# A change to a kernel

A Trainium2 kernel in raw Bass. Each change is traced through the code before it is run; then its result is given, and at the end why.

## The inputs

From the reference program:

~~~python
kernel_name = 'mk_decoder_preln_d4_seqx_r8_66ca7a'
~~~

The reference program's inputs, by name, type and shape:

~~~text
x: float32 [1, 1024, 128]
ctx_1024: float32 [1, 6404, 128]
mask_SxS_bc0: bool [1024, 1024]
mask_BxSxS2_if1: int32 [1, 1024, 6404]
mask_BxS2_bk0: bool [1, 6404]
mask_BxS2_if0: int32 [1, 6404]
L0_attn_Wq: float32 [128, 128]
L0_attn_Wk: float32 [32, 128]
L0_attn_Wv: float32 [32, 128]
L0_attn_Wp: float32 [128, 128]
L0_attn_q_gain: float32 [16]
L0_xattn_Wq: float32 [128, 128]
L0_xattn_Wk: float32 [128, 128]
L0_xattn_Wv: float32 [128, 128]
L0_xattn_hist_W: float32 [128, 256]
L0_xattn_hist_b: float32 [256]
L0_xattn_hist_ln_g: float32 [256]
L0_xattn_hist_ln_b: float32 [256]
L0_xattn_ctx_W1: float32 [256, 64]
L0_xattn_ctx_b1: float32 [64]
L0_xattn_ctx_W2: float32 [64, 1]
L0_xattn_ctx_b2: float32 [1]
L0_xattn_kg_W1: float32 [256, 128]
L0_xattn_kg_b1: float32 [128]
L0_xattn_kg_ln_g: float32 [128]
L0_xattn_kg_ln_b: float32 [128]
L0_xattn_kg_W2: float32 [128, 144]
L0_xattn_kg_b2: float32 [144]
L0_xattn_proj_W: float32 [128, 128]
L0_xattn_proj_b: float32 [128]
L0_ffn_Wg: float32 [128, 8]
L0_ffn_W1: float32 [8, 128, 256]
L0_ffn_W2: float32 [8, 256, 128]
L1_attn_time_decay: float32 [128]
L1_attn_time_first: float32 [128]
L1_attn_time_mix_k: float32 [1, 1, 128]
L1_attn_time_mix_v: float32 [1, 1, 128]
L1_attn_time_mix_r: float32 [1, 1, 128]
L1_attn_W_key: float32 [128, 128]
L1_attn_W_value: float32 [128, 128]
L1_attn_W_receptance: float32 [128, 128]
L1_attn_W_output: float32 [128, 128]
L1_xattn_Wq: float32 [128, 128]
L1_xattn_Wk: float32 [128, 128]
L1_xattn_Wv: float32 [128, 128]
L1_xattn_Wo: float32 [128, 128]
L1_xattn_bo: float32 [128]
L1_ffn_W1: float32 [128, 512]
L1_ffn_b1: float32 [512]
L1_ffn_W2: float32 [512, 128]
L1_ffn_b2: float32 [128]
L2_attn_w_qkv: float32 [384, 128]
L2_attn_w_out: float32 [128, 128]
L2_attn_b_out: float32 [128]
L2_attn_proj: float32 [8, 16, 128]
L2_xattn_q_w: float32 [128, 128]
L2_xattn_q_b: float32 [128]
L2_xattn_kv_w: float32 [128, 256]
L2_xattn_kv_b: float32 [256]
L2_xattn_proj_w: float32 [128, 128]
L2_xattn_proj_b: float32 [128]
L2_ffn_gate_w: bfloat16 [32, 128]
L2_ffn_bias: float32 [32]
L2_ffn_W1: bfloat16 [32, 128, 64]
L2_ffn_W3: bfloat16 [32, 128, 64]
L2_ffn_W2: bfloat16 [32, 64, 128]
L2_ffn_sw1: bfloat16 [64, 128]
L2_ffn_sw3: bfloat16 [64, 128]
L2_ffn_sw2: bfloat16 [128, 64]
L3_attn_Wq: float32 [4, 128, 128]
L3_attn_Wk: float32 [4, 128, 128]
L3_attn_Wv: float32 [4, 128, 128]
L3_attn_Wg: float32 [4, 128, 128]
L3_attn_Wo: float32 [4, 128, 128]
L3_attn_W1: float32 [4, 128, 256]
L3_attn_W2: float32 [4, 256, 128]
L3_attn_ln_scale: float32 [128]
L3_attn_ln_bias: float32 [128]
L3_attn_gn_scale: float32 [4, 128]
L3_attn_gn_bias: float32 [4, 128]
L3_xattn_Wk: float32 [128, 128]
L3_xattn_bk: float32 [128]
L3_xattn_Wv: float32 [128, 128]
L3_xattn_bv: float32 [128]
L3_xattn_Wq: float32 [128, 128]
L3_xattn_bq: float32 [128]
L3_xattn_Woff: float32 [80, 128]
L3_xattn_boff: float32 [80]
L3_xattn_Wo: float32 [128, 128]
L3_xattn_bo: float32 [128]
L3_ffn_W1: float32 [8, 128, 512]
L3_ffn_b1: float32 [8, 512]
L3_ffn_W2: float32 [8, 512, 128]
L3_ffn_b2: float32 [8, 128]
~~~

## The kernel

This version passes the check below. Parts that the changes do not touch are left out, as marked.

~~~python
from contextlib import ExitStack
import concourse.bass as bass
from concourse import mybir
P = 128
T = 1024
NT = T // P
D = 128
H = 16
HD = D // H
S = 6404
KT = (S + P - 1) // P
SP = KT * P
BANK = 512
# ... lines 14 to 16 left out
AX = mybir.AxisListType
# ... lines 18 to 25 left out
class InOrder:
    def __init__(self, eng, sem, base=0):
        self.eng, self.sem, self.base, self.n = eng, sem, base, 0
    def step(self, ins):
        ins.then_inc(self.sem, 1)
        self.n += 1
        self.eng.wait_ge(self.sem, self.base + self.n)
class Stage:
# ... lines 34 to 42 left out
    def sb(self, name, shape, dt=F32):
        return self.ctx.enter_context(self.nc.sbuf_tensor(self.unique(name), shape, dt))
    def sem(self, name):
        sem = self.nc.alloc_semaphore(self.unique(name))
        Stage.used.append(sem)
# ... lines 48 to 68 left out
    def sb(self, name, shape, dt=F32):
        return self.ctx.enter_context(self.nc.sbuf_tensor(name, shape, dt))
# ... lines 71 to 75 left out
def setup(k, need):
# ... lines 77 to 81 left out
    with Stage(nc) as s:
# ... lines 83 to 111 left out
        def _(dve):
# ... lines 113 to 115 left out
            nc.vector.tensor_scalar(k.lower[:], k.ident[:], LOWER, None, ALU.mult).then_inc(zeroed, 1)
# ... lines 117 to 139 left out
        both = s.sb("both", [P, NT, 2])
# ... lines 141 to 204 left out
def row(k, name, n, at=0):
    return k.dram[name][at:at + n].partition_broadcast(P)
def project(k, srcT, tiles, w, n, dst, bias=None, act=None):
    nc = k.nc
    per = BANK // n
# ... lines 210 to 355 left out
def choice_ffn(k):
    nc, dr = k.nc, k.dram
    E, F = 8, 256
    FC = F // P
    CAP = T // E
    with Stage(nc) as s:
# ... lines 362 to 368 left out
        with Stage(nc) as g:
# ... lines 370 to 377 left out
            shifted = g.sem("shifted")
# ... lines 379 to 400 left out
            def _(act):
                act.wait_ge(shifted, 1)
                nc.scalar.activation(probs[:], cand[:], ACT.Exp).then_inc(powers, 1)
            @block.vector
            def _(dve):
# ... lines 406 to 409 left out
                nc.vector.tensor_tensor(cand[:], lg, bc(red[:], [P, NT, E]), ALU.subtract).then_inc(shifted, 1)
# ... lines 411 to 442 left out
def time_mix_average(k, mixed):
    nc, dr = k.nc, k.dram
    with Stage(nc) as s:
# ... lines 446 to 492 left out
        def _(dve):
# ... lines 494 to 515 left out
            nc.vector.tensor_tensor(new[:], kk, m[:, 1:T + 1], ALU.subtract).then_inc(to_power, 1)
# ... lines 517 to 519 left out
            nc.vector.tensor_tensor(c2[:], uk[:], top[:], ALU.subtract).then_inc(to_power, 1)
# ... lines 521 to 534 left out
def linear_attention(k):
    nc, dr = k.nc, k.dram
    HH, HW = 8, 16
    with Stage(nc) as s:
# ... lines 539 to 542 left out
        same = s.sb("same", [P, P])
# ... lines 544 to 573 left out
        with Stage(nc) as g:
# ... lines 575 to 586 left out
            sums = g.sem("sums")
# ... lines 588 to 590 left out
            def _(pe):
                for h in range(HH):
# ... lines 593 to 613 left out
                    last.then_inc(sums, 1)
# ... lines 615 to 620 left out
            def _(dve):
# ... lines 622 to 624 left out
                for h in range(HH):
# ... lines 626 to 634 left out
                    if h >= 1:
                        dve.wait_ge(sums, h)
# ... lines 637 to 643 left out
                    dve.wait_ge(sums, h + 1)
# ... lines 645 to 652 left out
def routed_ffn(k):
    nc, dr = k.nc, k.dram
    E, F, TOP = 32, 64, 4
    PLACES = 2 * (2 * 256) * TOP // E
    PAIRS = E // 2
    with Stage(nc) as s:
# ... lines 659 to 663 left out
        with Stage(nc) as g:
            raw = g.sb("raw", [P, 3, E * F], BF16)
            before = g.sb("before", [P, P])
# ... lines 667 to 672 left out
            keys = g.sb("keys", [P, NT, E])
# ... lines 674 to 743 left out
        with Stage(nc) as g:
# ... lines 745 to 755 left out
            def _(pe):
# ... lines 757 to 770 left out
                def down_product(q):
                    pe.wait_ge(hid_ready, q + 1)
                    for t in range(NT):
                        m = P if q < PAIRS else F
                        w = wc[:, q, :] if q < PAIRS else k.wT["L2_ffn_sw2"][:]
                        last = nc.tensor.matmul(k.ps[:, 6 + t // 4, (t % 4) * P:(t % 4 + 1) * P],
                                                hid[0:m, q % 2, t * P:(t + 1) * P], w, start=(q == 0 and t % 4 == 0), stop=(q == PAIRS),
                                                skip_group_check=True)
# ... lines 779 to 812 left out
ONE = PARTS * HD
SHIFT = ONE + 1
ROWS = SHIFT + 3
SLOT = 64
# ... lines 817 to 820 left out
PAIRS = H // 2
def attend(k, tiles, q, keys, values, out, key_mask=None, mask8=None, causal=False):
# ... lines 823 to 826 left out
    NC, NG = len(chunks), len(kgroups)
    def span(t, c):
        lo, hi = chunks[c]
# ... lines 830 to 838 left out
    def before(p, a, b):
# ... lines 840 to 842 left out
    def items_of(p, par):
        first, last = isinstance(p, int) and p == 0, isinstance(p, int) and p == PAIRS - 1
# ... lines 845 to 848 left out
    def phases(eng, phase, straight=False):
# ... lines 850 to 858 left out
    with Stage(nc) as s:
        kstack = s.sb("kstack", [P, tiles, 2, SLOT], BF16)
        qstack = s.sb("qstack", [P, 2, NT, 2, SLOT], BF16)
        kturned = s.sb("kturned", [P, 2, n_keys], BF16)
        qturned = s.sb("qturned", [P, 2, T], BF16)
        vstack = s.sb("vstack", [P, 2, tiles, 2, HD + 1])
        left = s.sb("left", [P, max(tiles, NT), 2, HD])
        probs = s.sb("probs", [P, 4, T])
        maxima = s.sb("maxima", [P, 2 * NT, NC])
# ... lines 868 to 870 left out
        sums = s.sb("sums", [P, BANK])
        inverse = s.sb("inverse", [P, 2 * NT])
        junk = s.sb("junk", [P, 4, BANK], BF16)
# ... lines 874 to 880 left out
        ring_free = s.sem("ring_free")
        dve_order = s.sem("dve_order")
        shift_ready = s.sem("shift_ready")
        scores_filled = s.sem("scores_filled")
# ... lines 885 to 888 left out
        def ring(j):
            return 5 + j % 3
# ... lines 891 to 893 left out
        def split(e, o, src, stack, first, second, third, last_step=None):
# ... lines 895 to 907 left out
        def stacks(eng, e, o, pp, par):
# ... lines 909 to 914 left out
            eng.wait_ge(stacks_ready, pp + 1)
        @block.gpsimd
        def _(pool):
            pool.wait_ge(cleared, N_CLEAR)
            def value_stack(pp, par):
                src = values[:, :, 16 * pp:16 * pp + 16].rearrange("p t (a d) -> p t a d", a=2)
                nc.gpsimd.tensor_copy(vstack[:, par, :, :, 0:HD], src).then_inc(values_ready, 1)
# ... lines 922 to 928 left out
            for pp in range(2, PAIRS):
                pool.wait_ge(ring_filled, before(pp - 2, G, 1) + NG)
# ... lines 931 to 934 left out
        def _(pe):
            def ring_item(item, pp, par, base, j):
                bank = ring(j)
                pe.wait_ge(ring_free, base + max(j - 2, 0)) if not (isinstance(base, int) and base + max(j - 2, 0) == 0) else None
# ... lines 939 to 951 left out
                elif item[0] == "chunk":
                    _, a, t, c = item
                    if (a, t, c) == (0, 0, 0):
                        pe.wait_ge(ring_free, base + j)
                    lo, hi = span(t, c)
                    rows = slice(a * SLOT, a * SLOT + SHIFT)
# ... lines 958 to 964 left out
            def scores(p, par, n):
# ... lines 966 to 968 left out
                rows = slice(a * SLOT, a * SLOT + ROWS)
# ... lines 970 to 982 left out
                last.then_inc(scores_filled, 1)
            def weigh(p, par, t):
# ... lines 985 to 989 left out
                for a in range(2):
                    for b in range(2):
                        at = 32 * (2 * a + b)
# ... lines 993 to 1001 left out
            def phase(p, par):
# ... lines 1003 to 1006 left out
                at, third = 0, 0
                def some_items():
# ... lines 1009 to 1013 left out
                    at = upto
                for t in range(tiles):
# ... lines 1016 to 1025 left out
                    if not more and not last_phase:
                        pe.wait_ge(ring_free, base + len(items))
# ... lines 1028 to 1030 left out
            pe.wait_ge(ring_free, G)
# ... lines 1032 to 1036 left out
        def _(act):
            def phase(p, par):
                first = isinstance(p, int) and p == 0
                for n in range(2 * tiles):
                    act.wait_ge(scores_filled, 2 * tiles * p + n + 1)
# ... lines 1042 to 1044 left out
                    nc.scalar.activation(probs[:, (2 * tiles * par + n) % 4, q0:], score_buffer(n)[:, q0:], ACT.Exp,
                                         scale=(1.0 if mask8 is None else 1.0 / STEP8)).then_inc(probs_ready, 1)
                act.wait_ge(unit_done, tiles * (p + 1))
                if not first:
                    act.wait_ge(ring_filled, before(p, G, 1) + sums_place(p) + 1)
                for j in range(4):
                    nc.scalar.copy(sums[32 * j:32 * j + HD + 1, :], k.ps[32 * j:32 * j + HD + 1, 4, :]).then_inc(sums_taken, 1)
            phases(act, phase)
        @block.vector
        def _(dve):
            def ring_item(o, item, pp, par, base, j):
# ... lines 1056 to 1063 left out
                elif item[0] == "chunk":
                    _, a, t, c = item
                    lo, hi = span(t, c)
# ... lines 1067 to 1069 left out
                    else:
                        if j >= 4:
                            dve.wait_ge(ring_free, base + j - 3)
# ... lines 1073 to 1084 left out
                last.then_inc(ring_free, 1)
                if item == prepare[-2]:
                    dve.wait_ge(ring_free, base + j + 1)
# ... lines 1088 to 1106 left out
            nc.vector.memset(vstack[:], 1.0).then_inc(cleared, 1)
            nc.vector.memset(sums[:], 0.0).then_inc(cleared, 1)
            dve.wait_ge(cleared, 4)
            nc.vector.memset(kstack[:, :, :, SHIFT:ROWS], 1.0).then_inc(cleared, 1)
# ... lines 1111 to 1115 left out
            if causal:
                nc.vector.memset(maxima[:], -3.0e38).then_inc(no_maxima, 1)
# ... lines 1118 to 1129 left out
            phases(dve, phase, mask8 is not None)
            p = PAIRS - 1
            ring_item(InOrder(dve, dve_order, before(p, PREP, 2) + 2), ("sums",), p, 1, before(p, G, 1) + 1, 0)
def context_turned(k, s):
# ... lines 1134 to 1137 left out
    with Stage(nc) as g:
        rows = g.sb("rows", [P, KT, D])
# ... lines 1140 to 1146 left out
        def _(sp):
            sp.wait_ge(zeroed, 1)
            sp.dma_start(rows[0:rest, full, :], k.dram["ctx_1024"][0, full * P:S]).then_inc(loaded[3], 16)
            for i in range(3):
                sp.dma_start(rows[:, cuts[i]:cuts[i + 1], :],
                             k.dram["ctx_1024"][0, cuts[i] * P:cuts[i + 1] * P].rearrange("(t p) d -> p t d", p=P)).then_inc(loaded[i], 16)
        @block.tensor
        def _(pe):
            for i, ts in enumerate(groups):
# ... lines 1156 to 1162 left out
                for j, t in enumerate(ts):
                    last = nc.tensor.transpose(k.ps[:, i % NBANK, j * P:(j + 1) * P], rows[:, t, :], k.ident[:])
                last.then_inc(turned, 1)
        @block.vector
        def _(dve):
            nc.vector.memset(rows[:, full, :], 0.0).then_inc(zeroed, 1)
# ... lines 1169 to 1189 left out
def context_sides(k, ctxT, wk, wv, bk, bv):
    nc = k.nc
    groups = [range(a, min(a + 4, KT)) for a in range(0, KT, 4)]
    with Stage(nc) as s:
# ... lines 1194 to 1223 left out
        def _(act):
            for g, ts in enumerate(groups):
# ... lines 1226 to 1230 left out
                nc.scalar.activation(whole[:, g % 3, 0:n], k.ps[:, g % 3, 0:n], ACT.Identity,
                                     bias=0.0 if bk is None else bk).then_inc(whole_ready, 1)
                nc.scalar.activation(parts[:, g % 3, 0, 0:n], k.ps[:, g % 3, 0:n], ACT.Identity,
                                     bias=0.0 if bk is None else bk).then_inc(high_ready, 1)
        @block.vector
        def _(dve):
            dve.wait_ge(ones_set, 1)
            for g, ts in enumerate(groups):
# ... lines 1239 to 1243 left out
                nc.vector.tensor_tensor(rest[:, g % 3, 0:n], whole[:, g % 3, 0:n], parts[:, g % 3, 0, 0:n], ALU.subtract).then_inc(rest_ready, 1)
# ... lines 1245 to 1249 left out
                if bv is None:
# ... lines 1251 to 1255 left out
        def _(pool):
            nc.gpsimd.memset(vall[:, :, :, HD:HD + 1], 1.0).then_inc(ones_set, 1)
            for g, ts in enumerate(groups):
                n = len(ts) * P
                pool.wait_ge(mid_ready, g + 1)
                nc.gpsimd.tensor_tensor(rest[:, g % 3, 0:n], rest[:, g % 3, 0:n], parts[:, g % 3, 1, 0:n], ALU.subtract).then_inc(rest_done, 1)
# ... lines 1262 to 1264 left out
        def _(sp):
# ... lines 1266 to 1271 left out
            sp.dma_start(k.values_dram.rearrange("p h t d -> p (h t d)"), vall[:].rearrange("p h t d -> p (h t d)")).then_inc(values_stored, 16)
# ... lines 1273 to 1275 left out
def end_row(k, masked):
    nc, dr = k.nc, k.dram
    full, rest = S // P, S % P
    with Stage(nc) as s:
        ends = s.sb("ends", [KT, P])
        lost = s.sb("lost", [KT, P], mybir.dt.uint8)
# ... lines 1282 to 1288 left out
        def _(dve):
            nc.vector.memset(lost[:], 0).then_inc(zeroed, 1)
            dve.wait_ge(zeroed, 1)
            dve.wait_ge(loaded, 48 if masked is not None else 16)
            nc.vector.scalar_tensor_tensor(out=ends16[:], in0=lost[:], scalar=MINUS_INF, in1=ends[:], op0=ALU.mult, op1=ALU.min).then_inc(done, 1)
        @block.sync
        def _(sp):
            sp.dma_start(ends[:], dr["c_end_rows"]).then_inc(loaded, 16)
            if masked is not None:
                sp.wait_ge(zeroed, 1)
                sp.dma_start(lost[0:full, :], masked[0, 0:full * P].rearrange("(t n) -> t n", n=P)).then_inc(loaded, 16)
                sp.dma_start(lost[full:KT, 0:rest], masked[0:1, full * P:S]).then_inc(loaded, 16)
            sp.wait_ge(done, 1)
            sp.dma_start(k.ends_dram, ends16[:]).then_inc(stored, 16)
            sp.wait_ge(stored, 16)
HALVES = 2 * PAIRS
CHUNKS = [(a, min(a + BANK, SP)) for a in range(0, SP, BANK)]
# ... lines 1306 to 1313 stand in the diff
    for h in range(1, HALVES):
        queue.append([("piece", h, i) for i in range(LEAD, n)])
        if h + 1 < HALVES:
            queue[h] += ([("queries", (h + 1) // 2)] if h % 2 else []) + [("piece", h + 1, i) for i in range(LEAD)]
        queue[h].append(("shifted", h))
    out = list(queue[0])
    late = {}
    for h in range(HALVES):
        for i in range(WEIGHS):
            late.setdefault(h * KT + min(2 * i + lag, KT - 2 + lag), []).append(("weigh", h, i))
        late.setdefault((h + 1) * KT + lag + 2, []).append(("sums", h))
# ... lines 1325 to 1332 left out
            out += late.pop(h * KT + t, []) + spread[cut[2]:cut[3]]
    for u in sorted(late):
        out += late[u]
    return out
def cross(k, q, out, mask8=None, maskT=None):
    nc = k.nc
# ... lines 1339 to 1348 stand in the diff
        qturned = s.sb("qturned", [P, 2, T], BF16)
# ... lines 1350 to 1356 stand in the diff
        inverse = s.sb("inverse", [P, 4, 2])
        junk = s.sb("junk", [P, 2, 2 * BANK], BF16)
        fold = s.sb("fold", [P, 2 * (HD + 1)])
        cleared = s.sem("cleared")
        fold_loaded = s.sem("fold_loaded")
        ends_loaded = s.sem("ends_loaded")
        keys_loaded = [s.sem(f"keys_loaded{i}") for i in range(2)]
        values_loaded = [s.sem(f"values_loaded{i}") for i in range(2)]
# ... lines 1365 to 1367 left out
        ring_free = [s.sem(f"ring_free{i}") for i in range(2)]
        dve_order = s.sem("dve_order")
        shift_ready = s.sem("shift_ready")
        scores_filled = s.sem("scores_filled")
        probs_ready = s.sem("probs_ready")
        weighed = s.sem("weighed")
        sums_taken = s.sem("sums_taken")
        block = s.block()
        def ring(e):
# ... lines 1377 to 1383 stand in the diff
        def _(sp):
            sp.dma_start(fold[:], k.dram["c_fold"]).then_inc(fold_loaded, 16)
            sp.wait_ge(cleared, 5)
            for p in range(PAIRS):
                par = p % 2
                if p >= 2:
                    sp.wait_ge(weighed, WEIGHS * (2 * p - 2))
                for a in range(2):
                    row0 = 16 * p + 8 * a
                    for slot, part in enumerate((0, 0, 0, 1, 1, 2)):
                        at = a * SLOT + slot * HD
                        sp.dma_start(kturned[at:at + HD, par, :], k.keys_dram[part, row0:row0 + HD, :]).then_inc(keys_loaded[par], 16)
# ... lines 1396 to 1403 stand in the diff
            def stack(p):
                par = p % 2
                if p >= 2:
                    pool.wait_ge(ring_filled, ring_at["shifted", 2 * p - 3] + 1)
                src = q[:, :, 16 * p:16 * p + 16].rearrange("p t (a d) -> p t a d", a=2)
                def slot(i):
                    return qstack[:, par, :, :, i * HD:(i + 1) * HD]
                o.step(nc.gpsimd.tensor_copy(slot(0), src))
                o.step(nc.gpsimd.tensor_tensor(left[:], src, slot(0), ALU.subtract))
                o.step(nc.gpsimd.tensor_copy(slot(1), left[:]))
                o.step(nc.gpsimd.tensor_tensor(left[:], left[:], slot(1), ALU.subtract))
# ... lines 1415 to 1419 left out
            pool.wait_ge(cleared, 5)
            for p in range(PAIRS):
                stack(p)
        @block.tensor
        def _(pe):
            def piece(e):
# ... lines 1426 to 1443 stand in the diff
                p = e[1]
                pe.wait_ge(stack_ready, p + 1)
                ring_wait(pe, e)
                for t in range(NT):
                    last = nc.tensor.transpose(ring(e)[:, 0:BANK].bitcast(BF16)[:, t * P:(t + 1) * P],
                                               qstack[:, p % 2, t].rearrange("p a r -> p (a r)"), k.ident16[:])
                last.then_inc(ring_filled, 1)
            def shifted(e):
# ... lines 1452 to 1455 left out
                for m in range(4):
                    last = nc.tensor.transpose(ring(e)[:, 0:BANK].bitcast(BF16)[:, m * P:(m + 1) * P],
                                               qstack[:, p % 2, 4 * b + m].rearrange("p a r -> p (a r)"), k.ident16[:])
                last.then_inc(ring_filled, 1)
            def score(e):
                _, h, t, a = e
                p, b = divmod(h, 2)
                par, v = p % 2, 2 * (h * KT + t) + a
                if maskT is not None and a == 0:
# ... lines 1465 to 1486 stand in the diff
                for t in ts:
                    for a in range(2):
                        at = 32 * (2 * a + t % 2)
                        last = nc.tensor.matmul(k.ps[at:at + HD + 1, 3, :], vstack[:, p % 2, a, t, :],
                                                probs[:, (h * KT + t) % slots, a, :],
                                                start=(t < 2), stop=(t >= KT - 2), skip_group_check=True)
                last.then_inc(weighed, 1)
            def add_up(e):
# ... lines 1495 to 1498 left out
                for m in range(4):
                    last = nc.tensor.matmul(ring(e)[:, m * 32:m * 32 + 2 * (HD + 1)], sums[:, h % 2, m * P:(m + 1) * P], fold[:],
# ... lines 1501 to 1503 left out
            for e in steps:
                if e[0] == "piece":
                    piece(e)
                elif e[0] == "queries":
                    queries(e)
                elif e[0] == "shifted":
                    shifted(e)
# ... lines 1511 to 1517 left out
        def _(act):
            for e in steps:
                if e[0] == "score":
                    _, h, t, a = e
                    u = h * KT + t
                    act.wait_ge(scores_filled, 2 * u + a + 1)
                    if a == 0 and u >= slots:
                        act.wait_ge(weighed, weighs_with(u - slots))
                    nc.scalar.activation(probs[:, u % slots, a, :], k.ps[:, (2 * u + a) % 3, :], ACT.Exp,
                                         scale=(1.0 if maskT is None else 1.0 / STEP8)).then_inc(probs_ready, 1)
                elif e[0] == "queries":
                    act.wait_ge(ring_filled, ring_at[e] + 1)
                    nc.scalar.copy(qturned[:, e[1] % 2, :], ring(e)[:, 0:BANK].bitcast(BF16)).then_inc(ring_free[ring_at[e] % 2], 1)
                elif e[0] == "shifted":
                    p, b = divmod(e[1], 2)
                    act.wait_ge(ring_filled, ring_at[e] + 1)
                    nc.scalar.copy(qturned[:, p % 2, b * BANK:(b + 1) * BANK],
                                   ring(e)[:, 0:BANK].bitcast(BF16)[:, 0:BANK]).then_inc(ring_free[ring_at[e] % 2], 1)
                elif e[0] == "weigh" and e[2] == WEIGHS - 1:
                    h = e[1]
                    act.wait_ge(weighed, WEIGHS * (h + 1))
                    if h >= 2:
                        act.wait_ge(ring_filled, ring_at["sums", h - 2] + 1)
                    nc.scalar.copy(sums[:, h % 2, :], k.ps[:, 3, :]).then_inc(sums_taken, 1)
        @block.vector
        def _(dve):
            o = InOrder(dve, dve_order)
# ... lines 1545 to 1565 stand in the diff
                o.step(nc.vector.tensor_reduce(shift[:], maxima[:, b], AX.X, ALU.max, negate=True))
                parts = [qstack[:, p % 2, 4 * b:4 * b + 4, :, SHIFT + i].rearrange("p t a -> p a t") for i in range(3)]
                whole = shift[:].rearrange("p (a t) -> p a t", a=2)
                rest = shift_left[:].rearrange("p (a t) -> p a t", a=2)
                o.step(nc.vector.tensor_copy(parts[0], whole))
                o.step(nc.vector.tensor_tensor(rest, whole, parts[0], ALU.subtract))
                o.step(nc.vector.tensor_copy(parts[1], rest))
                o.step(nc.vector.tensor_tensor(rest, rest, parts[1], ALU.subtract))
                nc.vector.tensor_copy(parts[2], rest).then_inc(shift_ready, 1)
            def finish(e):
# ... lines 1576 to 1583 stand in the diff
                                        acc[:, :, :, 0:HD], bc(inverse[:], [P, 4, 2, HD]), ALU.mult).then_inc(ring_free[ring_at[e] % 2], 1)
            nc.vector.memset(kturned[:], 1.0).then_inc(cleared, 1)
            nc.vector.memset(qstack[:], 0.0).then_inc(cleared, 1)
            nc.vector.memset(maxima[:], -3.0e38).then_inc(cleared, 1)
            nc.vector.memset(k.ps[:, 3, :], 0.0).then_inc(cleared, 1)
            dve.wait_ge(cleared, 4)
            nc.vector.memset(qstack[:, :, :, :, ONE:ONE + 1], 1.0).then_inc(cleared, 1)
            for e in steps:
                if e[0] == "piece":
                    piece(e)
                elif e[0] == "sums":
                    finish(e)
def masked_attention(k):
    nc, dr = k.nc, k.dram
    with Stage(nc) as s:
# ... lines 1599 to 1602 left out
        mask8 = s.sb("mask8", [P, NT, SP], FP8)
# ... lines 1604 to 1606 left out
        with Stage(nc) as g:
# ... lines 1608 to 1631 left out
            def _(dve):
                o = InOrder(dve, order)
                nc.vector.memset(mask8[:, :, S:SP], 0.0).then_inc(kept, 1)
                for t in range(NT):
# ... lines 1636 to 1638 left out
                    nc.vector.tensor_scalar(mask8[:, t, 0:S].bitcast(mybir.dt.uint8), raw[:, t % 3, :], 0.0, byte[:, t:t + 1],
# ... lines 1640 to 1645 left out
        maskT = s.sb("maskT", [P, KT, T], FP8)
        mask_turned(k, mask8, maskT)
        cross(k, q, out, mask8, maskT)
        turn(k, out, outT)
        project_add(k, outT, k.wT["L1_xattn_Wo"][:], bo[:])
def mask_turned(k, mask8, maskT):
    nc = k.nc
    groups = [(t, range(a, min(a + 4, KT))) for t in range(NT) for a in range(0, KT, 4)]
    with Stage(nc) as s:
# ... lines 1655 to 1658 left out
        def place(i):
            t, cs = groups[i]
            return (maskT[:, cs[0]:cs[-1] + 1, t * P:(t + 1) * P],
                    k.ps[:, i % NBANK, 0:len(cs) * P].rearrange("p (c n) -> p c n", n=P))
        @block.tensor
        def _(pe):
            for i, (t, cs) in enumerate(groups):
                if i >= NBANK:
                    pe.wait_ge(odd_kept if i % 2 else even_kept, i // 2 - NBANK // 2 + 1)
                for j, c in enumerate(cs):
                    last = nc.tensor.matmul(k.ps[:, i % NBANK, j * P:(j + 1) * P], mask8[:, t, c * P:(c + 1) * P], k.ident16[:],
# ... lines 1670 to 1706 left out
def quantise(k, src, dstT, scale):
    nc = k.nc
    with Stage(nc) as s:
# ... lines 1710 to 1717 left out
        def _(dve):
            o = InOrder(dve, order)
            o.step(nc.vector.tensor_reduce(scale[:], src[:], AX.X, ALU.max, apply_absolute_value=True))
# ... lines 1721 to 1735 left out
def ternary_attention(k):
# ... lines 1737 to 1741 left out
    with Stage(nc) as s:
# ... lines 1743 to 1747 left out
        mask8 = s.sb("mask8", [P, NT, T], FP8)
        intT = s.sb("intT", [P, T], BF16)
        q = s.sb("q", [P, NT, D])
        keys = s.sb("keys", [P, NT, D])
        values = s.sb("values", [P, NT, D])
        out = s.sb("out", [P, NT, D])
        with Stage(nc) as g:
            rows = g.sb("rows", [P, 4, D])
# ... lines 1756 to 1758 left out
            normalise(k, loads=[(rows[0:r, i, :], dr["L0_attn_" + n]) for i, (n, r) in enumerate(names)] +
# ... lines 1760 to 1798 left out
            def _(pe):
# ... lines 1800 to 1802 left out
                at = 0
# ... lines 1804 to 1808 left out
        with Stage(nc) as g:
# ... lines 1810 to 1831 left out
            def _(dve):
# ... lines 1833 to 1850 left out
                for src, heads, at, fac in ((q[:], H, 0, var[:, :, 0:H]), (kk, KVH, D, var[:, :, H:H + KVH])):
                    src4 = src.rearrange("p t (h d) -> p t h d", d=HD)
                    dst4 = turn1[:, :, at:at + heads * HD].rearrange("p t (h d) -> p t h d", d=HD)
                    half = HD // 2
# ... lines 1855 to 1871 left out
        attend(k, NT, q, keys, values, out, None, mask8, causal=True)
# ... lines 1873 to 1891 left out
def context_kernels(k, kern, beside):
    nc, dr = k.nc, k.dram
    C, F = 2 * D, 64
    n = "L0_xattn_"
    with Stage(nc) as s:
        hist_w = s.sb("hist_w", [P, C])
        rows = s.sb("rows", [P, 3, C])
# ... lines 1899 to 1916 left out
        with Stage(nc) as g:
# ... lines 1918 to 1930 left out
            shifted = g.sem("shifted")
# ... lines 1932 to 1949 left out
            def _(dve):
# ... lines 1951 to 1955 left out
                nc.vector.tensor_scalar(hist_w[:], hist_w[:], mean[:, 0:1], None, ALU.subtract).then_inc(weights_ready, 1)
                for i, ts in enumerate(pairs):
                    dve.wait_ge(product, i + 1)
                    n = len(ts)
                    nc.vector.tensor_tensor(eh[:, ts[0]:ts[0] + n, :], k.ps[:, i % NBANK, 0:n * C].rearrange("p (t c) -> p t c", c=C),
                                            mid(rows[:, 0, :], n), ALU.add).then_inc(centred, 1)
# ... lines 1962 to 1965 left out
                for i, ts in enumerate(parts):
# ... lines 1967 to 1971 left out
                    nc.vector.tensor_tensor(part, part, mid(rows[:, 2, :], len(ts)), ALU.add).then_inc(shifted, 1)
            @block.scalar
            def _(act):
# ... lines 1975 to 1981 left out
                for i, ts in enumerate(parts):
                    act.wait_ge(shifted, i + 1)
# ... lines 1984 to 1986 left out
        with Stage(nc) as g:
# ... lines 1988 to 1999 left out
            def _(pe):
# ... lines 2001 to 2007 left out
                def narrow(i):
                    lo, hi = chunks[i]
# ... lines 2010 to 2024 left out
            def _(act):
                for i, (lo, hi) in enumerate(chunks):
# ... lines 2027 to 2029 left out
                    nc.scalar.activation(hid[:, i % 2, 0:hi - lo], k.ps[0:F, 4 + i % 3, 0:hi - lo], ACT.Gelu, bias=b1[:, 0:1]).then_inc(hid_ready, 1)
# ... lines 2031 to 2039 left out
        with Stage(nc) as g:
# ... lines 2041 to 2058 left out
            def _(dve):
                o = InOrder(dve, order)
                nc.vector.tensor_reduce(top[:, 0:1], weight[:], AX.X, ALU.max).then_inc(to_pe, 1)
                dve.wait_ge(from_pe, 1)
                nc.vector.tensor_reduce(lane[:, 0:1], k.ps[0:1, 0, 0:P], AX.X, ALU.max, negate=True).then_inc(to_pe, 1)
# ... lines 2064 to 2089 left out
                nc.vector.tensor_tensor(by_head, by_head, bc(red[:], [1, H, 9]), ALU.subtract).then_inc(to_act, 1)
# ... lines 2091 to 2130 left out
ROWS_IN, ROWS_OUT = 32, 30
WINDOW = 4 * ROWS_OUT
# ... lines 2133 to 2136 left out
def convolved_attention(k):
    nc, dr = k.nc, k.dram
    n = "L0_xattn_"
    with Stage(nc) as s:
# ... lines 2141 to 2209 left out
        def load_stacks(sp):
            for i, (stack, wide, use) in enumerate(((qstack, QW, (0, 1, 2, 0, 1, 0)), (kstack, T, (0, 0, 0, 1, 1, 2)))):
                sp.wait_ge(stored[i], 16)
                for slot, part in enumerate(use):
                    for odd in range(2):
                        first = 64 * odd + slot * HD
# ... lines 2216 to 2220 left out
        with Stage(nc) as g:
# ... lines 2222 to 2230 left out
            def _(dve):
                dve.wait_ge(turned, 1)
                for i in range(WINDOWS):
                    rows = min(WINDOW, T - i * WINDOW)
# ... lines 2235 to 2241 left out
def planes(k, qstack, kstack, v, kern, shifts, out, loaded):
# ... lines 2243 to 2246 left out
    with Stage(nc) as s:
# ... lines 2248 to 2285 left out
        def _(sp):
            sp.wait_ge(cleared, 4)
            for win in range(WINDOWS):
# ... lines 2289 to 2292 left out
                at = win * WINDOW
                for j in range(4):
                    if win < WINDOWS - 1:
                        sp.dma_start(lose[32 * j:32 * j + 32, par], rows_of(at, [[T, 32], [ROWS_OUT * T, 4]])).then_inc(masks_loaded[par], 16)
                    else:
                        sp.dma_start(lose[32 * j:32 * j + 32, par, 0:2], rows_of(at, [[T, 32], [ROWS_OUT * T, 2]])).then_inc(masks_loaded[par], 16)
                        sp.dma_start(lose[32 * j:32 * j + 4, par, 2], rows_of(at + 2 * ROWS_OUT, [[T, 4]])).then_inc(masks_loaded[par], 16)
                for i in range(blocks_of(win)):
                    first = max(at + ROWS_OUT * i - 1, 0)
                    skip = first - (at + ROWS_OUT * i - 1)
                    n = min(32 - skip, T - first)
                    sp.dma_start(keep[32 * i + skip:32 * i + skip + n, par, :], rows_of(first, [[T, n]])).then_inc(masks_loaded[par], 16)
# ... lines 2305 to 2316 left out
        def _(pe):
# ... lines 2318 to 2345 left out
            def weigh(u, ts):
# ... lines 2347 to 2351 left out
                for t in ts:
                    for j in range(4):
                        last = nc.tensor.matmul(k.ps[32 * j:32 * j + HD + 1, 7, 0:P], v[:, t, 4 * (u % 4) + j, :],
                                                powerT[:, u % 2, t, j].rearrange("p i r -> p (i r)"),
                                                start=(t == 0), stop=(t == NT - 1), skip_group_check=True)
# ... lines 2357 to 2451 left out
        def _(dve):
# ... lines 2453 to 2464 left out
            def keep_mixed(u, b):
# ... lines 2466 to 2469 left out
                for i in range(blocks_of(win)):
                    nc.vector.tensor_tensor_reduce(power[:, u % 2, i, b * BANK:(b + 1) * BANK], k.ps[:, i, :],
                                                   lose[:, win % 2, i, b * BANK:(b + 1) * BANK], 1.0, -3.0e38,
                                                   ALU.subtract, ALU.max, top[:, u % 2, i, b:b + 1]).then_inc(mixed_kept, 1)
            def place_top(u):
                n = blocks_of(u // 4)
                dve.wait_ge(mixed_kept, 2 * kept_before[u + 1])
                o.step(nc.vector.tensor_reduce(bias[:, u % 2, 0, 0:n], top[:, u % 2, 0:n, :], AX.X, ALU.max, negate=True))
# ... lines 2478 to 2518 left out
class Tally:
    def __init__(self):
        self.at = {}
    def add(self, *name):
        assert name not in self.at
        self.at[name] = len(self.at) + 1
    def __call__(self, *name):
        return self.at[name]
CHUNK = 2
CHUNKS_OF_T = NT // CHUNK
LAYERS, RH, RW, RF = 4, 8, 16, 256
HASHED, HASH_F = 8, 512
NEAR = 5
# ... lines 2532 to 2543 stand in the diff
        if kind == "chain":
            by_dve.add("var", n)
            by_act.add("dev", n)
            for i in range(LAYERS):
                for e in ("var1", "h1", "hT1", "rot", "qv", "state", "prod0", "prod1", "var2", "y", "yT", "var3", "h2", "hT2"):
                    by_dve.add(e, n, i)
# ... lines 2550 to 2558 left out
        else:
            for e in ("used", "shifted", "sampled", "sT", "var5", "h4", "hT4"):
# ... lines 2561 to 2574 left out
def last_layer(k, out):
# ... lines 2576 to 2580 left out
    steps = last_steps()
    lines_of = k.table_dram.rearrange("r (h c) -> (r h) c", h=H)
    with Stage(nc) as s:
# ... lines 2584 to 2635 left out
        X = s.sb("X", [P, CHUNK, D])
# ... lines 2637 to 2639 left out
        both = s.sb("both", [P, CHUNK, 2])
# ... lines 2641 to 2690 left out
        same = s.sb("same", [P, HASHED])
# ... lines 2692 to 2722 left out
        def _(pe):
# ... lines 2724 to 2727 left out
            def chain(c):
                for i in range(LAYERS):
# ... lines 2730 to 2750 left out
                    for j in range(CHUNK):
                        for g in range(4):
                            rows = slice(32 * g, 32 * g + 32)
# ... lines 2754 to 2757 left out
                    for j in range(CHUNK):
                        acc = k.ps[:, 0, W + j * P:W + (j + 1) * P]
                        nc.tensor.matmul(acc, kqT[:, W + j * P:W + (j + 1) * P], state[:, i, slot(c, j), :], start=True, stop=False,
                                         skip_group_check=True)
# ... lines 2762 to 2795 left out
            def post(t):
# ... lines 2797 to 2832 left out
        def _(act):
            def root(dst, src, at):
                act.wait_ge(vector_done, at)
                nc.scalar.activation(dst[:], src[:], ACT.Sqrt).then_inc(scalar_done, 1)
            def chain(c):
# ... lines 2838 to 2851 left out
            def post(t):
                act.wait_ge(vector_done, by_dve("shifted", t))
# ... lines 2854 to 2870 left out
        def _(dve):
            o = InOrder(dve, order)
            def centre(src, dst, stats, both, var, dev, inv, at, width):
# ... lines 2874 to 2877 left out
                dve.wait_ge(scalar_done, at)
# ... lines 2879 to 2936 left out
            def chain(c):
# ... lines 2938 to 2970 left out
            def post(t):
# ... lines 2972 to 2984 left out
                nc.vector.tensor_tensor(by_head, by_head, bc(top[:], [P, H, NEAR]), ALU.subtract).then_inc(vector_done, 1)
# ... lines 2986 to 2991 left out
                nc.vector.tensor_reduce(attended[:].rearrange("p (h d) -> p h d", h=H),
                                        weighted[:].rearrange("p (h j) d -> p h d j", h=H), AX.X, ALU.add).then_inc(vector_done, 1)
# ... lines 2994 to 3027 left out
            nc.vector.tensor_reduce(few[:, 0:1], free[:], AX.X, ALU.add).then_inc(counted, 1)
# ... lines 3029 to 3055 left out
def deformable_lines(k, loads, first_mask, last_mask, loaded):
# ... lines 3057 to 3059 left out
    with Stage(nc) as g:
# ... lines 3061 to 3079 left out
        with Stage(nc) as f:
# ... lines 3081 to 3112 left out
            def _(sp):
# ... lines 3114 to 3119 left out
                half = zero[:, 0:H * LINE // 2].rearrange("p (h r) -> p h r", h=H)
# ... lines 3121 to 3127 left out
def build(nc, dram, out, need=SUBLAYERS):
    k = Core(nc, dram)
    Stage.names = {}
    with k.ctx:
# ... lines 3132 to 3136 left out
        k.lower = k.sb("lower", [P, P], BF16)
        k.iota = k.sb("iota", [P, P])
        k.ones = k.sb("ones", [P, P])
        k.ps = k.ctx.enter_context(nc.psum_tensor("ps", [P, NBANK, BANK], F32))
# ... lines 3141 to 3143 left out
        k.values_dram = nc.dram_tensor("values_heads", (P, H, KT, HD + 1), F32, kind="Internal").ap()
# ... lines 3145 to 3167 left out
        both = np.stack([np.cos(ang), np.sin(ang)]).astype(f)
# ... lines 3169 to 3203 left out
~~~

## The check

Each version is built for the chip and then run in the instruction-level simulator with its race detector on. The run must end, and the outputs must be finite and agree with the reference within bounds. A version can fail by a data race, a semaphore race, a deadlock, NaN or inf, wrong values, a read of memory that it has not written, or a refusal by the build. The simulator fills memory that was never written with NaN and refuses most reads of bytes that still belong to an earlier tile.

## Change 1, to the kernel above

~~~diff
--- before.py
+++ after.py
@@ -1306,8 +1306,7 @@
 LEAD = 3
 WEIGHS = KT // 2 + 1
 def pieces():
-    todo = [[(m, c, min(2, len(CHUNKS) - c)) for m in range(4) for c in range(0, len(CHUNKS), 2)] for a in range(2)]
-    return [(a,) + todo[a][i] for i in range(len(todo[0])) for a in (1, 0)]
+    return [(m, c) for m in range(4) for c in range(len(CHUNKS))]
 def programme(lag, masked):
     n = len(pieces())
     queue = [[("queries", 0)] + [("piece", 0, i) for i in range(n)] + [("piece", 1, i) for i in range(LEAD)] + [("shifted", 0)]]
@@ -1339,10 +1338,15 @@
     half = pieces()
     slots = 6 if maskT is not None else 8
     steps = programme(3, maskT is not None)
-    ring_at = {}
+    ring_at, ring_clear, ring_read = {}, {}, {}
+    frees = [0, 0]
     for e in steps:
         if e[0] in ("piece", "queries", "shifted", "sums"):
+            at = len(ring_at) % 2
             ring_at[e] = len(ring_at)
+            ring_clear[e] = frees[at]
+            frees[at] += 2 if e[0] == "piece" and maskT is not None else 1
+            ring_read[e] = frees[at]
     with Stage(nc) as s:
         kturned = s.sb("kturned", [P, 2, SP], BF16)
         qstack = s.sb("qstack", [P, 2, NT, 2, SLOT], BF16)
@@ -1350,7 +1354,7 @@
         vstack = s.sb("vstack", [P, 2, 2, KT, HD + 1])
         left = s.sb("left", [P, NT, 2, HD])
         probs = s.sb("probs", [P, slots, 2, BANK])
-        maxima = s.sb("maxima", [P, 2, 8, len(CHUNKS) // 2 + 1])
+        maxima = s.sb("maxima", [P, 2, 8, len(CHUNKS)])
         shift = s.sb("shift", [P, 8])
         shift_left = s.sb("shift_left", [P, 8])
         sums = s.sb("sums", [P, 2, BANK])
@@ -1377,7 +1381,9 @@
             return k.ps[:, 4 + 2 * (ring_at[e] % 2):6 + 2 * (ring_at[e] % 2), :].rearrange("p a b -> p (a b)")
         def ring_wait(eng, e):
             if ring_at[e] >= 2:
-                eng.wait_ge(ring_free[ring_at[e] % 2], ring_at[e] // 2)
+                eng.wait_ge(ring_free[ring_at[e] % 2], ring_clear[e])
+        def read_wait(eng, e):
+            eng.wait_ge(ring_free[ring_at[e] % 2], ring_read[e])
         def weighs_with(u):
             return WEIGHS * (u // KT) + u % KT // 2 + 1
         @block.sync
@@ -1396,8 +1402,15 @@
                     if p < 2:
                         sp.dma_start(kturned[a * SLOT + ONE:a * SLOT + ONE + 1, par, :].rearrange("p (t n) -> p t n", n=P),
                                      k.ends_dram.unsqueeze(0)).then_inc(ends_loaded, 16)
-                sp.dma_start(vstack[:, par].rearrange("p a t d -> p (a t d)"),
-                             k.values_dram[:, 2 * p:2 * p + 2].rearrange("p a t d -> p (a t d)")).then_inc(values_loaded[par], 16)
+                if maskT is None:
+                    sp.dma_start(vstack[:, par].rearrange("p a t d -> p (a t d)"),
+                                 k.values_dram[:, 2 * p:2 * p + 2].rearrange("p a t d -> p (a t d)")).then_inc(values_loaded[par], 16)
+                else:
+                    sp.dma_start(vstack[:, par, 0].rearrange("p t d -> p (t d)"),
+                                 k.values_dram[:, 2 * p].rearrange("p t d -> p (t d)")).then_inc(values_loaded[par], 16)
+                    for to in range(2):
+                        sp.dma_start(vstack[SLOT * to:SLOT * to + SLOT, par, 1].rearrange("p t d -> p (t d)"),
+                                     k.values_dram[SLOT - SLOT * to:2 * SLOT - SLOT * to, 2 * p + 1].rearrange("p t d -> p (t d)")).then_inc(values_loaded[par], 16)
         @block.gpsimd
         def _(pool):
             o = InOrder(pool, pool_order)
@@ -1426,18 +1439,18 @@
                 _, h, i = e
                 p, b = divmod(h, 2)
                 par = p % 2
-                a, m, c, n = half[i]
+                m, c = half[i]
                 if b == 0 and i == 0:
                     pe.wait_ge(keys_loaded[par], 192 * (p // 2 + 1))
                     if p == 0:
                         pe.wait_ge(ends_loaded, 64)
-                    pe.wait_ge(ring_free[ring_at["queries", p] % 2], ring_at["queries", p] // 2 + 1)
+                    read_wait(pe, ("queries", p))
                 ring_wait(pe, e)
-                rows = slice(a * SLOT, a * SLOT + SHIFT)
                 t = 4 * b + m
-                for j in range(n):
-                    lo, hi = CHUNKS[c + j]
-                    last = nc.tensor.matmul(ring(e)[:, j * BANK:j * BANK + hi - lo], qturned[rows, par, t * P:(t + 1) * P],
+                lo, hi = CHUNKS[c]
+                for a in range(2):
+                    rows = slice(a * SLOT, a * SLOT + SHIFT)
+                    last = nc.tensor.matmul(ring(e)[:, a * BANK:a * BANK + hi - lo], qturned[rows, par, t * P:(t + 1) * P],
                                             kturned[rows, par, lo:hi], start=True, stop=True)
                 last.then_inc(ring_filled, 1)
             def queries(e):
@@ -1465,22 +1478,33 @@
                     for j in range(2):
                         if v + j >= 3:
                             pe.wait_ge(probs_ready, v + j - 2)
-                        nc.tensor.matmul(k.ps[:, (v + j) % 3, :], k.lower[:], maskT[:, t, b * BANK:(b + 1) * BANK],
-                                         start=True, stop=False, skip_group_check=True)
+                        for i in range(2):
+                            keys = slice(SLOT * i, SLOT * i + SLOT)
+                            to = SLOT * (i ^ j)
+                            nc.tensor.matmul(k.ps[to:to + SLOT, (v + j) % 3, :], k.lower[keys, keys], maskT[keys, t, b * BANK:(b + 1) * BANK],
+                                             start=True, stop=False, skip_group_check=True)
                 if (t, a) == (0, 0):
-                    pe.wait_ge(ring_free[ring_at["shifted", h] % 2], ring_at["shifted", h] // 2 + 1)
+                    read_wait(pe, ("shifted", h))
                 if maskT is None and v >= 3:
                     pe.wait_ge(probs_ready, v - 2)
                 rows = slice(a * SLOT, a * SLOT + ROWS)
-                nc.tensor.matmul(k.ps[:, v % 3, :], kturned[rows, par, t * P:(t + 1) * P],
-                                 qturned[rows, par, b * BANK:(b + 1) * BANK], start=maskT is None, stop=True,
-                                 skip_group_check=True).then_inc(scores_filled, 1)
+                if maskT is None or a == 0:
+                    last = nc.tensor.matmul(k.ps[:, v % 3, :], kturned[rows, par, t * P:(t + 1) * P],
+                                            qturned[rows, par, b * BANK:(b + 1) * BANK], start=maskT is None, stop=True,
+                                            skip_group_check=True)
+                else:
+                    for to in range(2):
+                        first = t * P + SLOT - SLOT * to
+                        last = nc.tensor.matmul(k.ps[SLOT * to:SLOT * to + SLOT, v % 3, :], kturned[rows, par, first:first + SLOT],
+                                                qturned[rows, par, b * BANK:(b + 1) * BANK], start=False, stop=True,
+                                                skip_group_check=True)
+                last.then_inc(scores_filled, 1)
             def weigh(e):
                 _, h, i = e
                 p = h // 2
                 ts = range(2 * i, min(2 * i + 2, KT))
                 if i == 0:
-                    pe.wait_ge(values_loaded[p % 2], 16 * (p // 2 + 1))
+                    pe.wait_ge(values_loaded[p % 2], (16 if maskT is None else 48) * (p // 2 + 1))
                     if h:
                         pe.wait_ge(sums_taken, h)
                 pe.wait_ge(probs_ready, 2 * (h * KT + ts[-1]) + 2)
@@ -1545,21 +1569,23 @@
             def piece(e):
                 _, h, i = e
                 b = h % 2
-                a, m, c, n = half[i]
-                lo, size = CHUNKS[c][0], CHUNKS[c + n - 1][1] - CHUNKS[c][0]
+                m, c = half[i]
+                lo, hi = CHUNKS[c]
                 at = ring_at[e]
                 dve.wait_ge(ring_filled, at + 1)
-                dst = maxima[:, b, 4 * a + m, c // 2:c // 2 + 1]
                 if maskT is None:
-                    nc.vector.tensor_reduce(dst, ring(e)[:, 0:size], AX.X, ALU.max).then_inc(ring_free[at % 2], 1)
+                    dst = maxima[:, b, :, c].rearrange("p (a m) -> p a m", a=2)[:, :, m]
+                    nc.vector.tensor_reduce(dst, ring(e).rearrange("p (a n) -> p a n", a=2)[:, :, 0:hi - lo], AX.X,
+                                            ALU.max).then_inc(ring_free[at % 2], 1)
                 else:
                     ring_wait(dve, e)
-                    nc.vector.tensor_tensor_reduce(junk[:, at % 2, 0:size], ring(e)[:, 0:size],
-                                                   mask8[:, 4 * b + m, lo:lo + size].bitcast(mybir.dt.uint8), 1.0, -3.0e38,
-                                                   ALU.subtract, ALU.max, dst).then_inc(ring_free[at % 2], 1)
+                    for a in range(2):
+                        nc.vector.tensor_tensor_reduce(junk[:, at % 2, a * BANK:a * BANK + hi - lo], ring(e)[:, a * BANK:a * BANK + hi - lo],
+                                                       mask8[:, 4 * b + m, lo:hi].bitcast(mybir.dt.uint8), 1.0, -3.0e38,
+                                                       ALU.subtract, ALU.max, maxima[:, b, 4 * a + m, c:c + 1]).then_inc(ring_free[at % 2], 1)
                 if i == len(half) - 1:
-                    for x in (at - 1, at):
-                        dve.wait_ge(ring_free[x % 2], x // 2 + 1)
+                    read_wait(dve, ("piece", h, i - 1))
+                    read_wait(dve, e)
                     place_shift(h)
             def place_shift(h):
                 p, b = divmod(h, 2)
@@ -1576,8 +1602,7 @@
                 p, b = divmod(e[1], 2)
                 dve.wait_ge(ring_filled, ring_at[e] + 1)
                 if e[1]:
-                    before = ring_at["sums", e[1] - 1]
-                    dve.wait_ge(ring_free[before % 2], before // 2 + 1)
+                    read_wait(dve, ("sums", e[1] - 1))
                 acc = ring(e)[:, 0:P].rearrange("p (m r) -> p m r", m=4)[:, :, 0:2 * (HD + 1)].rearrange("p m (a r) -> p m a r", a=2)
                 o.step(nc.vector.reciprocal(inverse[:], acc[:, :, :, HD]))
                 nc.vector.tensor_tensor(out[:, 4 * b:4 * b + 4, 16 * p:16 * p + 16].rearrange("p m (a d) -> p m a d", a=2),
@@ -2532,12 +2557,8 @@
 HN = H * NEAR
 LINE = 4 * HD
 def last_steps():
-    steps = [("chain", 0), ("chain", 1)]
-    for c in range(CHUNKS_OF_T):
-        if 2 <= c + 1 < CHUNKS_OF_T:
-            steps.append(("chain", c + 1))
-        steps += [("post", t) for t in range(CHUNK * c, CHUNK * c + CHUNK)]
-    return steps
+    steps = [("chain", c) for c in range(CHUNKS_OF_T - 1)] + [("post", t) for t in range(CHUNK)]
+    return steps + [("chain", CHUNKS_OF_T - 1)] + [("post", t) for t in range(CHUNK, NT)]
 def last_tallies():
     by_pe, by_act, by_dve = Tally(), Tally(), Tally()
     for kind, n in last_steps():
~~~

### Trace

1. The hunks, in order.
- `pieces`: 56 entries `(a, m, c, n)` become 52 entries `(m, c)`.
- `cross` head: `ring_clear` and `ring_read` hold running counts for the two `ring_free` semaphores.
- `maxima`: last dimension 7 becomes 13.
- `ring_wait` and `read_wait` use the new counts.
- Masked `vstack` load: three DMAs, with head `a = 1` swapped by 64 partitions.
- PE `piece`: one chunk, both heads, one ring bank each.
- PE `score`: mask products become 64x64, and the `a = 1` product becomes two of 64 rows. Banks 0 to 2.
- `weigh`: 48 instead of 16 on `values_loaded`.
- DVE `piece` and `finish`: new operands and waits.
- `last_steps`: a new order of chains and posts.

2. Sizes. `KT` is 51 and `SP` is 6528. `CHUNKS` has 13 entries, the last being 6144 to 6528, 384 wide. `pieces()` gives 4 * 13 = 52 entries: the first is (0, 0), entry 26 is (2, 0), the last is (3, 12). `maxima` grows from 448 to 832 bytes per partition, which is small. Every column of `maxima[:, b]` is written once per half, at `4 * a + m` and `c`, before `place_shift` reduces it.

3. Ring counts, masked. Steps begin with `("queries", 0)` at place 0, then piece 0 at place 1, piece 1 at place 2, piece 2 at place 3.
- Queries: `ring_clear` 0, `ring_read` 1 on semaphore 0.
- Place 1: 0 and 2 on semaphore 1.
- Place 2: 1 and 3 on semaphore 0.
- Place 3: 2 and 4 on semaphore 1.

DVE increments twice per masked piece, through `.then_inc(ring_free[at % 2], 1)` inside `for a in range(2)`. ACT increments once for queries and shifted, and `finish` once. These match `2 if e[0] == "piece" and maskT is not None else 1`. Unmasked, the single reduce increments once.

4. Can a wait be met by the wrong increment? PE fills place x only after `ring_clear`, the sum of all earlier uses of that parity. No consumer of x can increment before `ring_filled` reaches x + 1. The first increment of a masked piece leaves the count one below the value any waiter wants. `read_wait` on an older item asks for a total that only that item's last increment completes. `ring_filled` still gets one increment per item, so the pool's and ACT's waits by `ring_at[...] + 1` hold. The first lines of `shifted` and `add_up` are left out; nothing is concluded from them.

5. The last piece of a half. The waits are on `("piece", h, i - 1)` and `e`, with i = 51. For h >= 1 the queue holds pieces 3 to 51 in a row; for h = 0 all 52 are in a row. Could `sums` fall between pieces 50 and 51 and give both the same parity? `("sums", h)` is put at `(h + 1) * KT + lag + 2`, five tiles into a half of 51, while the last pieces should come near the end; the spreading lines are left out. If parities are opposite, the two waits cover every earlier increment of both semaphores, so all `maxima` writes have landed.

6. PE `piece`. Head 0 uses partitions 0 to 48 and head 1 uses 64 to 112, as `SHIFT` is 49. They write `ring(e)[:, 0:512]` and `[:, 512:1024]`, so banks 4 and 5, or 6 and 7. Different row tiles write different banks. Only the second matmul increments; the Trainium skill's TensorE page states that matmuls complete in program order, so one increment on the last is sound.

7. DVE `piece`. Unmasked, `maxima[:, b, :, c]` is [P, 8], viewed as a and m, and `[:, :, m]` is [P, 2]. The input is [P, 2, hi - lo], so the X reduction has shape [P, 2] and lands at `4 * a + m`. Masked, the two reductions write `junk` at 0 and at `BANK`, and different `maxima` columns. The second does not read what the first writes. Reuse of `junk[:, at % 2]` is guarded by `ring_wait(dve, e)`. Each operand has at most one PSUM input.

8. The values. `vstack[:, par, 0]` takes head 2p whole. For `to = 0`, partitions 0 to 63 take DRAM rows 64 to 127; for `to = 1`, partitions 64 to 127 take rows 0 to 63. All 128 partitions are written. Three DMAs give 48 per load. p = 0 waits for 48, p = 2 for 96, p = 6 for 192. Reloading is still behind the `weighed` wait.

9. The swapped scores. For `a = 1`, `to = 0`, `first = t * P + 64`, so partitions 0 to 63 hold keys 64 to 127; `to = 1` holds keys 0 to 63. The mask for j = 1: i = 0 has `to = 64`, i = 1 has `to = 0`. Keys 0 to 63 land at 64 to 127 in mask, score and `vstack` alike, so each value meets its own probability. At t = 50, `first` is at most 6464 and ends at 6528, within `kturned`.

10. Accumulation. `lower[keys, keys]` is a diagonal 64x64 block of the scaled identity, so a product is the scaled mask. Each `start=True` writes two whole quadrants. Does the second clear the first's bits? The Trainium skill's PSUM page gives the zero region as the bank times the quadrants written, so i = 0 and i = 1 do not touch each other's bits. The `start=False` products then add in every quadrant. Start partitions 0 and 64 are legal tile positions.

11. Bank use within PE. For one j, the masks run in row tiles 0 and 64 into the same bank, but in different quadrants. More delicate: at `a = 0`, the score from row tile 0 writes partitions 64 to 127 of bank `v % 3`, which mask j = 0, i = 1 wrote from row tile 64. The PSUM page measures a collision for two row tiles on one bank and quadrant at once, and quotes AWS against any row-tile sharing of a bank.

Between them stands mask j = 1, i = 0, in row tile 0, issued after j = 0, i = 1. Matmuls start and complete in order. The score needs row tile 0, busy with that mask of equal length, so the earlier product has completed before the score can follow it there. For `a = 1`, row tile 64 was last used by j = 1, i = 1, issued after j = 1, i = 0, and the `a = 0` score is queued between. Overlap on the same quadrant appears excluded by queue order, though no semaphore excludes it. This stays a risk.

12. Bank reuse against ACT. Before each j's masks, `probs_ready` reaches `v + j - 2`, so the reader of `v + j - 3` is done. For v = 2, j = 1, the wait is 1, freeing bank 0. ACT waits for `scores_filled` at `2 * u + a + 1`, incremented by the last product of each head.

13. `last_steps`. With four chunks the order was chains 0, 1, posts 0 and 1, chain 2, posts 2 and 3, chain 3, the rest. Now it is chains 0, 1, 2, posts 0 and 1, chain 3, posts 2 to 7. Every post still follows its chain. Tallies are built from the same list. Does chain 2 overwrite what posts 0 and 1 read? `X` holds one chunk and chain 1 already preceded post 0, so posts cannot take chunk 0 from `X`. Where they read it is left out, so this part can be neither closed nor made into a fault.

14. Weighing. No certain fault is found. The riskiest new access is the `a = 0` score adding from row tile 0 over a mask from row tile 64; what closes it is the in-order mask j = 1, i = 0 in between. Behind it comes the unseen buffering in `last_layer`. Ring counts, swapped halves and DMA totals all agree. The forecast is a pass, with a PSUM conflict as the likeliest alternative.

Verdict before the run: it passes the check (chance of passing: 64 in 100).

### Result

The version failed with a data race.

~~~text
PsumBankConflict: PSUM bank conflict (core 0): PE WRITE(ps) and the earlier PE WRITE(ps) both use PSUM bank 1, partitions 64-95, and nothing orders them: the earlier instruction is PE instruction #8204 and engine PE is only synchronized with PE instructions through #8201. PSUM collision: two Tensor Engine matmuls from different row tiles (stationary operands at SBUF partitions 0 and 64, tiling mode 64x64) write the same PSUM bank quadrant (partitions 64-127 and 64-127) without ordering. The PE array runs different row tiles of one tiling mode concurrently; on trn2 this is NRT error 1004 (PSUM_COLLISION) at 4 or more fp32 columns per matmul and silently wrong sums at 1-2 columns.
Prior Instruction I-16785 :  PE Matmult out=[dt.float32@ps_set+262656:[[4096, 64], [1, 512]]] in=[dt.float8e5@maskT_1_set:[[52224, 64], [1, 512]], dt.bfloat16@lower_set:[[128, 64], [1, 64]]] start_tensor_calc=True stop_tensor_calc=False tile_size=(64, 64) tile_position=(0, 64) 
Current Instruction I-16790 :  PE Matmult out=[dt.float32@ps_set+262656:[[4096, 64], [1, 512]]] in=[dt.bfloat16@qturned_2_set+131072:[[2048, 52], [1, 512]], dt.bfloat16@kturned_2_set+835584:[[13056, 52], [1, 64]]] start_tensor_calc=False stop_tensor_calc=True tile_size=(64, 64) tile_position=(64, 64)  update:S[scores_filled_2]++1
~~~

## Trying a fix

The prior write, PE #8204, is mask product j = 1, i = 0: `lower` and `maskT` at partitions 0-63, `to` = 64, bank 1. The current write is the `a = 1`, `to = 1` score, whose operands start at partition 64: tile (64, 64) on the same bank and partitions. The 64x64 split of the masks gave them separate row tiles. PE is synchronized only through #8201, so nothing orders the two; queue order, on which step 11 rested, is not enough across row tiles. A repair can supply a wait between masks and scores. One completion count after all four masks, waited for before the `a = 0` score, keeps the 64x64 tiles and also covers the row-tile-0 score over the mask written from row tile 64.

~~~diff
--- before.py
+++ after.py
@@ -1367,4 +1367,5 @@
         keys_loaded = [s.sem(f"keys_loaded{i}") for i in range(2)]
         values_loaded = [s.sem(f"values_loaded{i}") for i in range(2)]
+        mask_placed = s.sem("mask_placed")
         pool_order = s.sem("pool_order")
         stack_ready = s.sem("stack_ready")
@@ -1482,6 +1483,8 @@
                             keys = slice(SLOT * i, SLOT * i + SLOT)
                             to = SLOT * (i ^ j)
-                            nc.tensor.matmul(k.ps[to:to + SLOT, (v + j) % 3, :], k.lower[keys, keys], maskT[keys, t, b * BANK:(b + 1) * BANK],
-                                             start=True, stop=False, skip_group_check=True)
+                            last = nc.tensor.matmul(k.ps[to:to + SLOT, (v + j) % 3, :], k.lower[keys, keys], maskT[keys, t, b * BANK:(b + 1) * BANK],
+                                                    start=True, stop=False, skip_group_check=True)
+                    last.then_inc(mask_placed, 1)
+                    pe.wait_ge(mask_placed, h * KT + t + 1)
                 if (t, a) == (0, 0):
                     read_wait(pe, ("shifted", h))
~~~

The last mask's increment follows the completion of all four, and the wait for `h * KT + t + 1` stands before both heads' scores, so every mask is ordered before the products that add to it. Each tile increments once and waits at once, so no later increment can race and no deadlock arises. One more semaphore is needed. The main remaining risk is a fault hidden so far in the reordered `last_layer`, whose buffering is left out. Chance of passing: 77 in 100.

The patched version passed the check.

The run confirms that a completion wait between the masks and the scores removes the reported conflict; the patched version was not run on a chip. The patch cures the fault and keeps the 64x64 masks and the swapped halves. Placed before the `a = 0` score, the wait gives up any overlap of that score with the masks, though the message names only the `a = 1` pair.

## Why change 1 failed

The deciding rule is in the message and the Trainium skill's PSUM page: different row tiles of one tiling mode must be ordered before they write one bank and quadrant. Before the change, one mask product over all 128 rows protected these lines, since no 64-row mask existed to share a mode with a score.

The PSUM page measures error 1004 from four columns for such writes at the same time; here there are 512. Whether this issue order really overlaps them on a chip, with a mask, the `a = 0` score and the `to = 0` product between, is not run and not settled by a page.

The trace in hindsight. Step 11 went wrong. It raised the right hazard and reached the `a = 1` score, then all but closed it (it still noted a risk) with "Overlap on the same quadrant appears excluded by queue order, though no semaphore excludes it." That turned in-order start and completion into a claim that one product ends before the next begins. The TensorE page shows tiles running concurrently about 4 ns apart, and one product's drain under the next one's fill; the PSUM page leaves row-tile synchronization to software.

The step also ranked the `a = 0` pair first. That score writes all 128 partitions, so its column tile differs from the masks' 64x64. The pair that shares a mode can be read from the slices. Step 14 repeated the closure. Its other worry, `last_layer`, stands unchanged in the patched version, which passed.

To carry over. When a change splits a matmul into row tiles of 32 or 64 rows, write down row tile, column tile and bank for every product that writes there; two row tiles of one mode on the same bank and quadrant need a completion wait or an explicit drain between them, since PE queue order does not count for them.
